# Completion waits in the Pool constant-building prologue of a two-layer fp32r graph-attention kernel

A Trainium2 kernel in raw Bass, reviewed for correctness before it was run.

## The reference

~~~python
import numpy as np
import jax
import jax.numpy as jnp
def _softmax(x, axis=-1):
    return jax.nn.softmax(x, axis=axis)
def _gelu(x):
    return jax.nn.gelu(x, approximate=True)
def _silu(x):
    return jax.nn.silu(x)
def _sigmoid(x):
    return jax.nn.sigmoid(x)
def _layernorm(x, axis=-1, eps=1e-5):
    m = jnp.mean(x, axis=axis, keepdims=True)
    v = jnp.var(x, axis=axis, keepdims=True)
    return (x - m) / jnp.sqrt(v + eps)
def _scatter_add(tgt, idx, src, axis=0):
    return tgt.at[idx].add(src)
def _segment_sum(src, seg, n):
    return jax.ops.segment_sum(src, seg, n)
kernel_name = 'mk_adj_preln_d1_adj_768_9c093e'
def setup_inputs(seed: int = 0):
    np.random.seed(seed)
    _w = jnp.asarray
    def _rec_inputs():
        import jax
        import jax.numpy as jnp
        _gk = jax.random.key(seed)
        x = -0.0004039 + 1 * jax.random.normal(jax.random.fold_in(_gk, 1), (128, 64, 768), jnp.float32)
        _a = jax.random.bernoulli(jax.random.fold_in(_gk, 2), 0.0625, (128, 64, 64))
        _af = _a.astype(jnp.float32)
        adj = _af
        return x, adj
    x, adj = _rec_inputs()
    def _L0_gnn_setup():
        import jax, jax.numpy as jnp
        import numpy as np
        B, S, H, L = (32, 512, 768, 2)
        def _layer_norm(z, a, b, eps=0.001):
            mu = jnp.mean(z, axis=-1, keepdims=True)
            sigma = jnp.std(z, axis=-1, keepdims=True, ddof=1)
            return (z - mu) / (sigma + eps) * a + b
        key = jax.random.key(seed)
        ks = jax.random.split(key, 6)
        hidden_state = jax.random.normal(ks[0], (B, S, H), dtype=jnp.float32)
        adjacency_matrix = (jax.random.uniform(ks[1], (B, S, S)) < 0.2).astype(jnp.float32)
        W_left = 0.05 * jax.random.normal(ks[2], (L, H, H), dtype=jnp.float32)
        W_right = 0.05 * jax.random.normal(ks[3], (L, H, H), dtype=jnp.float32)
        W_lin = 0.05 * jax.random.normal(ks[4], (L, H, H), dtype=jnp.float32)
        b_lin = jnp.zeros((L, H), dtype=jnp.float32)
        ln_a = jnp.ones((L, H), dtype=jnp.float32)
        ln_b = jnp.zeros((L, H), dtype=jnp.float32)
        return {'hidden_state': hidden_state, 'adjacency_matrix': adjacency_matrix, 'W_left': W_left, 'W_right': W_right, 'W_lin': W_lin, 'b_lin': b_lin, 'ln_a': ln_a, 'ln_b': ln_b}
    _L0_gnn_all = _L0_gnn_setup()
    _L0_gnn_in = {k: v for k, v in _L0_gnn_all.items() if k in ('W_left', 'W_right', 'W_lin', 'b_lin', 'ln_a', 'ln_b', )}
    del _L0_gnn_all
    return {
        "x": x,
        "adj": adj,
        "L0_gnn_W_left": _L0_gnn_in["W_left"],
        "L0_gnn_W_right": _L0_gnn_in["W_right"],
        "L0_gnn_W_lin": _L0_gnn_in["W_lin"],
        "L0_gnn_b_lin": _L0_gnn_in["b_lin"],
        "L0_gnn_ln_a": _L0_gnn_in["ln_a"],
        "L0_gnn_ln_b": _L0_gnn_in["ln_b"],
    }
def reference(x, adj, L0_gnn_W_left, L0_gnn_W_right, L0_gnn_W_lin, L0_gnn_b_lin, L0_gnn_ln_a, L0_gnn_ln_b):
    import jax
    import jax.numpy as jnp
    def _L0_gnn_ref(hidden_state, adjacency_matrix, W_left, W_right, W_lin, b_lin, ln_a, ln_b):
        import jax, jax.numpy as jnp
        import numpy as np
        B, S, H, L = (32, 512, 768, 2)
        def _layer_norm(z, a, b, eps=0.001):
            mu = jnp.mean(z, axis=-1, keepdims=True)
            sigma = jnp.std(z, axis=-1, keepdims=True, ddof=1)
            return (z - mu) / (sigma + eps) * a + b
        temper = float(np.sqrt(H))
        adj = adjacency_matrix
        adj_tri = jnp.triu(adj, k=1)
        diag_mask = jnp.triu(adj, k=0) - adj_tri
        h = hidden_state
        for l in range(L):
            m_left = jnp.einsum('bsh,oh->bso', h, W_left[l])
            m_right = jnp.einsum('bsh,oh->bso', h, W_right[l])
            u_left = jnp.einsum('bih,bjh->bij', h, m_left) / temper
            u_right = jnp.einsum('bih,bjh->bij', h, m_right) / temper
            u = u_left * adj_tri + u_left * diag_mask + u_right * jnp.swapaxes(adj_tri, 1, 2)
            delta_exp_u = jnp.exp(u) * adj
            attention = delta_exp_u / (jnp.sum(delta_exp_u, axis=2, keepdims=True) + 1e-10)
            h_lin = jnp.einsum('bsh,oh->bso', h, W_lin[l]) + b_lin[l]
            ctx = jnp.matmul(attention, h_lin)
            h = jax.nn.relu(_layer_norm(ctx, ln_a[l], ln_b[l]))
        return h
    h = jnp.maximum(_layernorm(x, axis=-1), 0.0)
    x = x + _L0_gnn_ref(h, adj, L0_gnn_W_left, L0_gnn_W_right, L0_gnn_W_lin, L0_gnn_b_lin, L0_gnn_ln_a, L0_gnn_ln_b)
    return x
_drawn_inputs = setup_inputs
def setup_inputs(seed=0):
    import zlib
    import numpy as np
    out = dict(_drawn_inputs(seed))
    spreads = {'L0_gnn_b_lin': (0.0, 0.1), 'L0_gnn_ln_a': (1.0, 0.2), 'L0_gnn_ln_b': (0.0, 0.1)}
    factors = {}
    for name, (base, spread) in spreads.items():
        noise = np.random.default_rng([zlib.crc32(name.encode()), seed]).standard_normal(out[name].shape)
        drawn = base * np.exp(spread * noise) if base else spread * noise
        out[name] = jnp.asarray(drawn.astype(out[name].dtype))
    for name, factor in factors.items():
        out[name] = (out[name] * factor).astype(out[name].dtype)
    return out
~~~

## The kernel before

This version failed with a data race:

~~~text
RaceCondition: Serialization hazard (Pool instruction with Q7 core 4 reading SBUF partitions 64-79 then Pool instruction with Q7 core 0 reading SBUF partitions 64-79): the earlier instruction is Pool instruction #12 and engine Pool is only synchronized with Pool instructions through #7 when the current instruction issues; two Q7 cores both reading, or both writing, the same 16 SBUF partitions at the same time can corrupt data and hang the Pool engine (seen on trn2 hardware). Make the Pool engine wait for the earlier instruction's completion before it issues the current one.
Earlier instruction:
I-488 :  PL TensorScalarAffineSelect out=[dt.float32@ident_set:[[128, 128], [1, 128]]] in=[R[Pool_val_1065353216_489], dt.float32@ident_set:[[128, 128], [1, 128]]] base=0 pattern=[[1, 128]] channel_multiplier=-1 compare_op=AluOpType.not_equal fill_value=nan  update:S[const_ready]++1
Current instruction:
I-493 :  PL TensorScalarAffineSelect out=[dt.bfloat16@upper_set+4096:[[64, 64], [1, 64]]] in=[R[Pool_zero], dt.bfloat16@upper_set+4096:[[64, 64], [1, 64]]] base=0 pattern=[[1, 64]] channel_multiplier=-1 compare_op=AluOpType.is_ge fill_value=nan  update:S[const_ready]++1
~~~

~~~python
from contextlib import ExitStack
import concourse.bass as bass
from concourse import mybir
F32 = mybir.dt.float32
F32R = mybir.dt.float32r
BF16 = mybir.dt.bfloat16
ALU = mybir.AluOpType
ACT = mybir.ActivationFunctionType
HI, LO = 0, 1
LEFT, RIGHT, LIN = 0, 1, 2
PASSES = ((HI, HI), (LO, HI), (HI, LO))
M_BANKS = 4
C_BANKS = 2
TILES = 4
ET_ORDER = (0, 2, 1, 3)
H_SLOTS = (0, 1, 2, 0)
LOADED_BY = {0: (0, 3), 1: (1, 1), 2: (1, 2), 3: (1, 0)}
def m_phase_steps(extra, prepare):
    steps = [("Mpart", 0, 0), ("Mpart", 1, 0), ("Mpart", 0, 1), *extra.get(0, []), ("Mpart", 1, 1), *extra.get(1, [])]
    for oc in range(1, 6):
        for k in (2 * oc, 2 * oc + 1):
            steps += [("M", k), *extra.get(k, [])]
        steps += [("S", oc - 1)]
        if oc == 3:
            steps += [("X", t, 2) for t in prepare]
        if oc == 4:
            steps += [("N", t, 2) for t in prepare]
    return steps
def weight_extras(jobs, slots):
    out = {}
    for k, names in zip(slots, jobs):
        out.setdefault(k, []).extend(("W", *n) for n in names)
    return out
def iteration_steps(has_next, norm_next, norm_after, weights_h=(), extra=None):
    w = [[("W", *n)] for n in weights_h] + [[]] * 8
    nxt = (lambda *s: list(s)) if has_next else (lambda *s: [])
    steps = [("H", 0, 0), *w[0], ("H", 0, 1), ("S", 5), *w[1], ("U", 0), ("U", 1), ("U", 2), ("U", 3),
             ("EM", 0), ("EM", 2), *nxt(("T", 0)), ("H", 1, 0), *w[2]]
    steps += [("X", 3, 1)] if norm_next else []
    steps += [("H", 1, 1), *w[3], ("ET", 0), ("ET", 2), ("EM", 1), ("EM", 3), *nxt(("adj",), ("T", 1))]
    steps += [("N", 3, 1)] if norm_next else []
    steps += [("H", 2, 0), *w[4], ("C", 0), ("ET", 1), ("ET", 3), ("H", 2, 1), *w[5], *nxt(("T", 2)),
              ("H", 3, 0), ("F", 0), ("C", 1), *w[6], ("H", 3, 1), *w[7], *nxt(("T", 3))]
    tail = {0: [("F", 1), ("C", 2)], 1: [("A",)], 2: [("F", 2), ("C", 3)], 3: [("F", 3)]}
    if not has_next:
        return steps + tail[0] + tail[2] + tail[3]
    for k, more in (extra or {}).items():
        tail[k] = tail.get(k, []) + more
    return steps + m_phase_steps(tail, (0, 1, 2) if norm_after else ())
def regions(groups):
    blocks = range(6)
    sides = [(m, b) for b in blocks for m in (LEFT, RIGHT)]
    lins = [(LIN, b) for b in blocks]
    extra = weight_extras(
        [[n] for n in sides[2:]] + [[n] for n in lins[0:3]] + [lins[3:5], lins[5:]],
        (0, 1, 2, 3, 4, 5, 6, 7, 8, 9, 7, 8, 9, 10, 11))
    start = [("X", 0, 1), ("X", 1, 1), ("X", 2, 1), ("N", 0, 1), ("T", 0), ("N", 1, 1), ("T", 1), ("N", 2, 1), ("T", 2)]
    start += [("A",), ("W", *sides[0]), ("W", *sides[1]), ("X", 3, 1), ("N", 3, 1), ("T", 3)]
    steps0 = start + m_phase_steps(extra, (0, 1, 2))
    parts = [(-1, 0, False, steps0)]
    half = groups // 2
    steady0 = iteration_steps(True, True, True)
    parts.append((0, half - 2, True, steady0))
    parts.append((half - 2, half - 1, False, iteration_steps(True, True, False)))
    extra = weight_extras([[n] for n in sides[8:]] + [[n] for n in lins], (0, 1, 3, 4, 5, 6, 7, 8, 9, 10))
    parts.append((half - 1, half, False, iteration_steps(True, False, False, sides[:8], extra)))
    parts.append((half, groups - 2, True, iteration_steps(True, False, False)))
    parts.append((groups - 2, groups - 1, False, iteration_steps(True, False, False)))
    parts.append((groups - 1, groups, False, iteration_steps(False, False, False)))
    out, at = [], 0
    for first, end, looped, steps in parts:
        jobs = [s for s in steps if s[0] in "TCW"]
        out.append((first, end, looped, steps, at, len(jobs)))
        at += len(jobs) * (end - first)
    return out
def gnn_kernel(nc, x, adj, w_left, w_right, w_lin, b_lin, ln_a, ln_b, h1, out):
    B, S, _ = adj.shape
    H = x.shape[2]
    L = w_left.shape[0]
    P = 128
    KC = H // P
    HALF = H // 2
    HC = KC // 2
    ROWS = TILES * P
    PER = B * S // ROWS
    GROUPS = L * PER
    M_JOBS = 2 * KC + 2 * TILES
    H_JOB = 2 * KC
    W_JOBS = 3 * KC
    INV_TEMPER = 1.0 / float(H) ** 0.5
    DDOF = H / (H - 1.0)
    EPS_STD, EPS_SUM, EPS_LN = 1e-3, 1e-10, 1e-5
    assert 2 * S == P and H == 2 * HALF and L == 2 and TILES == 4 and KC == 6
    PARTS = regions(GROUPS)
    weights = (w_left, w_right, w_lin)
    x_rows = x.rearrange("b s h -> (b s) h")
    out_rows = out.rearrange("b s h -> (b s) h")
    adj_group = adj.rearrange("(g t b) i j -> g (b i) t j", g=PER, t=TILES)
    with ExitStack() as ctx:
        def sb(name, shape, dt):
            return ctx.enter_context(nc.sbuf_tensor(name, shape, dt))
        def sem(name):
            return ctx.enter_context(nc.semaphore(name))
        wt = sb("wt", [P, 3, 2, KC, H], F32R)
        ht = sb("ht", [P, 2, KC, ROWS], F32R)
        mt = sb("mt", [P, 2, 2, 2, ROWS], F32R)
        hl = sb("hl", [P, 3, 2, H], F32R)
        rows = sb("rows", [P, 3, H], F32)
        side = sb("side", [P, 4, H], F32)
        vec = sb("vec", [P, 3, H], F32)
        ebd = sb("ebd", [P, 2, P], F32)
        et = sb("et", [P, TILES, 2, P], F32R)
        mask = sb("mask", [P, TILES, 2, S], F32)
        adj2 = sb("adj2", [P, TILES, 2, S], F32)
        um = sb("um", [P, 2, S], F32)
        us = sb("us", [P, TILES, S], F32)
        ident = sb("ident", [P, P], F32)
        upper = sb("upper", [P, S], BF16)
        lower = sb("lower", [P, S], BF16)
        powers = sb("powers", [P, 2], F32)
        stats = sb("stats", [P, 2, 6], F32)
        xstats = sb("xstats", [P, 2, 6], F32)
        mom = sb("mom", [P, TILES, 2], F32)
        xmom = sb("xmom", [P, TILES, 2], F32)
        col = sb("col", [P, 9, TILES], F32)
        ESUM, VAR, STD, FLOOR, DEN, SCALE, XVAR, XRSTD, XSHIFT = range(9)
        pm = ctx.enter_context(nc.psum_tensor("pm", [P, M_BANKS, 512], F32))
        pu = ctx.enter_context(nc.psum_tensor("pu", [P, TILES, 2 * P], F32))
        pc = ctx.enter_context(nc.psum_tensor("pc", [P, C_BANKS, 512], F32))
        const_base = sem("const_base")
        const_ready = sem("const_ready")
        vec_loaded = sem("vec_loaded")
        adj_loaded = sem("adj_loaded")
        x_loaded = [sem(f"x_loaded{i}") for i in range(3)]
        res_loaded = [sem(f"res_loaded{i}") for i in range(2)]
        w_loaded = [sem(f"w_loaded{i}") for i in range(4)]
        stored = [sem(f"stored{i}") for i in range(2)]
        m_full = sem("m_full")
        m_hi = sem("m_hi")
        m_clear = sem("m_clear")
        c_full = sem("c_full")
        ht_hi = sem("ht_hi")
        w_hi = sem("w_hi")
        c_clear = sem("c_clear")
        u_full = sem("u_full")
        u_masked = sem("u_masked")
        u_summed = sem("u_summed")
        e_exp = sem("e_exp")
        e_masked = sem("e_masked")
        et_full = sem("et_full")
        et_hi = sem("et_hi")
        et_clear = sem("et_clear")
        a_full = sem("a_full")
        mask_ready = sem("mask_ready")
        c_stats = sem("c_stats")
        c_moments = sem("c_moments")
        c_var = sem("c_var")
        c_floor = sem("c_floor")
        c_std = sem("c_std")
        c_den = sem("c_den")
        c_scale = sem("c_scale")
        f_centred = sem("f_centred")
        f_affine = sem("f_affine")
        f_done = sem("f_done")
        x_stats = sem("x_stats")
        x_moments = sem("x_moments")
        x_var = sem("x_var")
        x_rstd = sem("x_rstd")
        x_shift = sem("x_shift")
        x_norm = sem("x_norm")
        def ring_after(part, G, step, halves=2):
            first, _, _, steps, at, grow = part
            jobs = [s for s in steps if s[0] in "TCW"]
            return 2 * grow * (G - first) + 2 * (at + jobs.index(step)) + halves
        def tile_count(G, n, per=1):
            return 4 * per * G + per * n
        def x_load_count(G, t):
            return 32 * G + (32 if t == 3 else 16) if t in (0, 3) else 16 * G + 16
        def w_slot(G, step):
            order = [s for p in PARTS for s in p[3] if s[0] == "W"]
            layer = 0 if G < 0 else 1
            i = order.index(step, W_JOBS * layer)
            if layer == 0:
                return i, i % 4, 16 * (i // 4 + 1)
            i1 = i - W_JOBS
            used = len(range(2 + i1 % 2, W_JOBS, 4))
            return i, 2 + i1 % 2, 16 * (used + i1 // 2 + 1)
        def wait_from(engine, semaphore, value):
            if isinstance(value, int) and value <= 0:
                return
            engine.wait_ge(semaphore, value)
        def each_part(engine, walk):
            for part in PARTS:
                first, end, looped = part[:3]
                if looped:
                    with engine.Fori(first, end) as G:
                        walk(part, G)
                else:
                    walk(part, first)
        def w_order():
            return [s for p in PARTS for s in p[3] if s[0] == "W"]
        block = ctx.enter_context(nc.Block())
        @block.sync
        def _(sp):
            order = w_order()
            def load_weights(i):
                layer = i // W_JOBS
                _, mat, ob = order[i]
                slot = i % 4 if layer == 0 else 2 + (i - W_JOBS) % 2
                sp.dma_start(side[:, slot, :], weights[mat][layer, ob * P:(ob + 1) * P, :]).then_inc(w_loaded[slot], 16)
            def load_vectors(layer):
                for i, v in enumerate((b_lin, ln_a, ln_b)):
                    sp.dma_start(vec[:, i, :], v[layer:layer + 1, :].to_broadcast([P, H])).then_inc(vec_loaded, 16)
            def load_adjacency(g):
                for twin in range(2):
                    sp.dma_start(adj2[:, :, twin, :], adj_group[g]).then_inc(adj_loaded, 16)
            def load_rows(source, g, t):
                sp.dma_start(rows[:, H_SLOTS[t], :], source[bass.ds((g * TILES + t) * P, P), :]).then_inc(
                    x_loaded[H_SLOTS[t]], 16)
            def load_residual(row_tile, t):
                sp.dma_start(side[:, 2 + t % 2, :], x_rows[bass.ds(row_tile * P, P), :]).then_inc(res_loaded[t % 2], 16)
            for t in range(3):
                load_rows(x_rows, 0, t)
            for i in range(2):
                load_weights(i)
            load_adjacency(0)
            for i in range(2, 4):
                load_weights(i)
            load_vectors(0)
            def walk(part, G):
                first, end, looped, steps, _, _ = part
                layer = 1 if first >= PER else 0
                g = G - PER * layer
                for step in steps:
                    kind = step[0]
                    if kind == "T":
                        on, t = LOADED_BY[step[1]]
                        g2_first = first + 1 + on
                        if g2_first < GROUPS:
                            sp.wait_ge(c_full, ring_after(part, G, step))
                            if g2_first < PER:
                                load_rows(x_rows, G + 1 + on, t)
                            else:
                                g2 = G + 1 + on - PER
                                if first < PER:
                                    sp.wait_ge(stored[t % 2], 32 * g2 + 16 * (t // 2) + 16)
                                load_rows(h1, g2, t)
                    if kind == "adj":
                        sp.wait_ge(e_masked, tile_count(G, 4, 2))
                        nxt = 0 if first == PER - 1 else g + 1
                        load_adjacency(nxt)
                    if kind == "W":
                        i, _, _ = w_slot(first, step)
                        last = (i < W_JOBS) and i + 4 < W_JOBS or i >= W_JOBS and i + 2 < 2 * W_JOBS
                        if last:
                            sp.wait_ge(c_full, ring_after(part, G, step))
                            load_weights(i + (4 if i < W_JOBS else 2))
                        elif i >= 2 * W_JOBS - 2:
                            sp.wait_ge(c_full, ring_after(part, G, step))
                            t = (i - 2 * W_JOBS) % 2
                            load_residual(t, t)
                    if kind == "F":
                        t = step[1]
                        dest = out_rows if layer else h1
                        sp.wait_ge(f_done, tile_count(G, t + 1))
                        sp.dma_start(dest[bass.ds((g * TILES + t) * P, P), :], side[:, t % 2, :]).then_inc(stored[t % 2], 16)
                        if layer and (first < GROUPS - 1 or t < 2):
                            load_residual(g * TILES + t + 2, t)
                        if first == PER - 1 and t == 3:
                            load_vectors(1)
                    if first == PER - 2 and step == ("N", 3, 1):
                        for i in range(W_JOBS, W_JOBS + 2):
                            load_weights(i)
                if first == PER - 1:
                    for t in range(2):
                        sp.wait_ge(stored[t], 32 * PER)
            each_part(sp, walk)
            for t in range(2):
                sp.wait_ge(stored[t], 16 * 2 * GROUPS)
        @block.gpsimd
        def _(pool):
            nc.gpsimd.memset(ident[:], 0.0).then_inc(const_base, 1)
            nc.gpsimd.memset(upper[:], 1.0).then_inc(const_base, 1)
            nc.gpsimd.memset(lower[:], 1.0).then_inc(const_base, 1)
            nc.gpsimd.memset(ebd[:], 0.0).then_inc(const_ready, 1)
            nc.gpsimd.memset(powers[:, 0:1], 0.5).then_inc(const_ready, 1)
            nc.gpsimd.memset(powers[:, 1:2], -0.5).then_inc(const_ready, 1)
            pool.wait_ge(const_base, 3)
            nc.gpsimd.affine_select(out=ident[:], in_=ident[:], compare_op=ALU.not_equal, fill=1.0, base=0,
                                    pattern=[[1, P]], channel_multiplier=-1).then_inc(const_ready, 1)
            for b in range(2):
                nc.gpsimd.affine_select(out=upper[b * S:(b + 1) * S, :], in_=upper[b * S:(b + 1) * S, :],
                                        compare_op=ALU.is_ge, fill=0.0, base=0,
                                        pattern=[[1, S]], channel_multiplier=-1).then_inc(const_ready, 1)
                nc.gpsimd.affine_select(out=lower[b * S:(b + 1) * S, :], in_=lower[b * S:(b + 1) * S, :],
                                        compare_op=ALU.is_gt, fill=0.0, base=0,
                                        pattern=[[-1, S]], channel_multiplier=1).then_inc(const_ready, 1)
            pool.wait_ge(const_ready, 8)
            def walk(part, G):
                first, end, looped, steps, _, _ = part
                for step in steps:
                    kind = step[0]
                    if kind == "C":
                        t = step[1]
                        pool.wait_ge(c_var, tile_count(G, t + 1))
                        nc.gpsimd.tensor_tensor(col[:, STD, t:t + 1], col[:, VAR, t:t + 1], powers[:, 0:1],
                                                ALU.pow).then_inc(c_std, 1)
                    if kind == "X":
                        t = step[1]
                        pool.wait_ge(x_var, tile_count(G + step[2], t + 1))
                        nc.gpsimd.tensor_tensor(col[:, XRSTD, t:t + 1], col[:, XVAR, t:t + 1], powers[:, 1:2],
                                                ALU.pow).then_inc(x_rstd, 1)
            each_part(pool, walk)
        @block.tensor
        def _(pe):
            pe.wait_ge(const_ready, 8)
            def transposes(part, G, step, source):
                for half in range(2):
                    pe.wait_ge(c_clear, ring_after(part, G, step, half - 1) + C_BANKS)
                    for j in range(HC):
                        kc = half * HC + j
                        last = nc.tensor.transpose(pc[:, half, j * P:(j + 1) * P], source[:, kc * P:(kc + 1) * P], ident[:])
                    last.then_inc(c_full, 1)
            def project(k, c0, c1):
                oc, side_ = k // 2, k % 2
                n = 0
                for kc in range(KC):
                    for a, b in PASSES:
                        last = nc.tensor.matmul(pm[:, k % M_BANKS, c0:c1], wt[:, side_, a, kc, oc * P:(oc + 1) * P],
                                                ht[:, b, kc, c0:c1], start=(n == 0), stop=(n == 3 * KC - 1))
                        n += 1
                return last
            def walk(part, G):
                first, end, looped, steps, _, _ = part
                N = G + 1
                fresh = first in (-1, PER - 1)
                for step in steps:
                    kind = step[0]
                    if kind == "T":
                        t = step[1]
                        if first + 1 < PER:
                            pe.wait_ge(x_norm, tile_count(N, t + 1))
                        else:
                            pe.wait_ge(x_loaded[H_SLOTS[t]], x_load_count(N, t))
                        transposes(part, G, step, rows[:, H_SLOTS[t], :])
                    elif kind == "W":
                        _, slot, count = w_slot(first, step)
                        pe.wait_ge(w_loaded[slot], count)
                        transposes(part, G, step, side[:, slot, :])
                    elif kind in ("M", "Mpart"):
                        k = step[1]
                        if kind == "M" or step[2] == 0:
                            pe.wait_ge(m_clear, M_JOBS * N + k - M_BANKS + 1 + M_BANKS)
                        if fresh and (kind == "M" or step[2] == 0):
                            pe.wait_ge(c_clear, ring_after(part, G, ("W", k % 2, k // 2)) + C_BANKS)
                        if kind == "M":
                            project(k, 0, ROWS).then_inc(m_full, 1)
                        elif step[2] == 0:
                            pe.wait_ge(c_clear, ring_after(part, G, ("T", 1)) + C_BANKS)
                            project(k, 0, ROWS // 2)
                        else:
                            pe.wait_ge(c_clear, ring_after(part, G, ("T", 3)) + C_BANKS)
                            project(k, ROWS // 2, ROWS).then_inc(m_full, 1)
                    elif kind == "S":
                        oc = step[1]
                        Q = G if oc == KC - 1 else N
                        pe.wait_ge(m_clear, M_JOBS * Q + 2 * oc + 2 + M_BANKS)
                        if oc == 0:
                            pe.wait_ge(mask_ready, 3 * N + 3)
                        for t in range(TILES):
                            for n, (a, b) in enumerate(PASSES):
                                last = nc.tensor.matmul(
                                    pu[:, t, :], ht[:, a, oc, t * P:(t + 1) * P],
                                    mt[:, oc % 2, b, :, t * P:(t + 1) * P],
                                    start=(oc == 0 and n == 0 and t % 2 == 0),
                                    stop=(oc == KC - 1 and n == 2), skip_group_check=True)
                            if oc == KC - 1 and t % 2 == 1:
                                last.then_inc(u_full, 1)
                    elif kind == "H":
                        t, half = step[1:]
                        j = H_JOB + 2 * t + half
                        pe.wait_ge(m_clear, M_JOBS * G + j - M_BANKS + 1 + M_BANKS)
                        n = 0
                        for kc in range(KC):
                            for a, b in PASSES:
                                last = nc.tensor.matmul(
                                    pm[:, j % M_BANKS, 0:HALF], ht[:, a, kc, t * P:(t + 1) * P],
                                    wt[:, LIN, b, kc, half * HALF:(half + 1) * HALF],
                                    start=(n == 0), stop=(n == 3 * KC - 1))
                                n += 1
                        last.then_inc(m_full, 1)
                    elif kind == "ET":
                        t = step[1]
                        p = ET_ORDER.index(t)
                        pe.wait_ge(e_masked, tile_count(G, p + 1, 2))
                        if p >= 2:
                            pe.wait_ge(et_clear, tile_count(G, p - 1))
                        nc.tensor.transpose(pu[:, t, 0:P], ebd[:, t // 2, :], ident[:]).then_inc(et_full, 1)
                    elif kind == "A":
                        pe.wait_ge(adj_loaded, 32 * N + 32)
                        wait_from(pe, et_clear, tile_count(N, 0))
                        for t in range(TILES):
                            last = nc.tensor.transpose(pu[:, t, 0:P], adj2[:, t, :, :].rearrange("p a b -> p (a b)"), ident[:])
                        last.then_inc(a_full, 1)
                    elif kind == "C":
                        t = step[1]
                        pe.wait_ge(et_clear, tile_count(G, ET_ORDER.index(t) + 1))
                        pe.wait_ge(m_clear, M_JOBS * G + H_JOB + 2 * t + 2 + M_BANKS)
                        for half in range(2):
                            pe.wait_ge(c_clear, ring_after(part, G, step, half - 1) + C_BANKS)
                            for n, (a, b) in enumerate(PASSES):
                                last = nc.tensor.matmul(
                                    pc[:, half, 0:HALF], et[:, t, a, :],
                                    hl[:, H_SLOTS[t], b, half * HALF:(half + 1) * HALF], start=(n == 0), stop=(n == 2))
                            last.then_inc(c_full, 1)
                    if kind == "W" and step == [s for s in steps if s[0] == "W"][-1]:
                        pe.wait_ge(c_clear, ring_after(part, G, step) + C_BANKS)
            each_part(pe, walk)
        @block.scalar
        def _(act):
            def walk(part, G):
                first, end, looped, steps, _, _ = part
                N = G + 1
                layer = 1 if first >= PER else 0
                for step in steps:
                    kind = step[0]
                    if kind in ("T", "W"):
                        for half in range(2):
                            act.wait_ge(c_full, ring_after(part, G, step, half + 1))
                            src = pc[:, half, 0:HALF].rearrange("p (c n) -> p c n", c=HC)
                            if kind == "T":
                                t = step[1]
                                dst = ht[:, HI, half * HC:(half + 1) * HC, t * P:(t + 1) * P]
                                nc.scalar.copy(dst, src).then_inc(ht_hi, 1)
                            else:
                                mat, ob = step[1:]
                                dst = wt[:, mat, HI, half * HC:(half + 1) * HC, ob * P:(ob + 1) * P]
                                nc.scalar.copy(dst, src).then_inc(w_hi, 1)
                    elif kind == "M" or kind == "Mpart" and step[2] == 1:
                        k = step[1]
                        act.wait_ge(m_full, M_JOBS * N + k + 1)
                        nc.scalar.copy(mt[:, k // 2 % 2, HI, k % 2, :], pm[:, k % M_BANKS, :]).then_inc(m_hi, 1)
                    elif kind == "H":
                        t, half = step[1:]
                        j = H_JOB + 2 * t + half
                        act.wait_ge(m_full, M_JOBS * G + j + 1)
                        nc.scalar.copy(hl[:, H_SLOTS[t], HI, half * HALF:(half + 1) * HALF],
                                       pm[:, j % M_BANKS, 0:HALF]).then_inc(m_hi, 1)
                    elif kind == "U":
                        t = step[1]
                        act.wait_ge(u_summed, tile_count(G, t + 1))
                        nc.scalar.activation(us[:, t, :], us[:, t, :], ACT.Exp, scale=INV_TEMPER).then_inc(e_exp, 1)
                    elif kind == "ET":
                        t = step[1]
                        act.wait_ge(et_full, tile_count(G, ET_ORDER.index(t) + 1))
                        nc.scalar.copy(et[:, t, HI, :], pu[:, t, 0:P]).then_inc(et_hi, 1)
                    elif kind == "N":
                        t = step[1]
                        act.wait_ge(x_shift, tile_count(G + step[2], t + 1))
                        row = rows[:, H_SLOTS[t], :]
                        nc.scalar.activation(row, row, ACT.Relu, bias=col[:, XSHIFT, t:t + 1],
                                             scale=col[:, XRSTD, t:t + 1]).then_inc(x_norm, 1)
                    elif kind == "F" and layer == 0:
                        t = step[1]
                        act.wait_ge(f_affine, tile_count(G, t + 1))
                        nc.scalar.activation(side[:, t % 2, :], side[:, t % 2, :], ACT.Relu).then_inc(f_done, 1)
            each_part(act, walk)
        @block.vector
        def _(dve):
            nc.vector.memset(um[:, 0, 0:1], 0.0).then_inc(m_clear, M_BANKS)
            nc.vector.memset(um[:, 1, 0:1], 0.0).then_inc(c_clear, C_BANKS)
            dve.wait_ge(const_ready, 8)
            def wait_alone(semaphore, value):
                dve.wait_ge(semaphore, value)
                nc.vector.memset(um[:, 0, 0:1], 0.0)
            def low_part(dst, src, hi):
                return nc.vector.tensor_tensor(dst, src, hi.bitcast(F32), ALU.subtract)
            def walk(part, G):
                first, end, looped, steps, _, _ = part
                N = G + 1
                layer = 1 if first >= PER else 0
                for step in steps:
                    kind = step[0]
                    if kind in ("T", "W"):
                        for half in range(2):
                            src = pc[:, half, 0:HALF].rearrange("p (c n) -> p c n", c=HC)
                            if kind == "T":
                                t = step[1]
                                dve.wait_ge(ht_hi, tile_count(N, t, 2) + half + 1)
                                at = (slice(half * HC, (half + 1) * HC), slice(t * P, (t + 1) * P))
                                op = low_part(ht[:, LO, at[0], at[1]], src, ht[:, HI, at[0], at[1]])
                            else:
                                mat, ob = step[1:]
                                dve.wait_ge(w_hi, 2 * w_slot(first, step)[0] + half + 1)
                                at = (slice(half * HC, (half + 1) * HC), slice(ob * P, (ob + 1) * P))
                                op = low_part(wt[:, mat, LO, at[0], at[1]], src, wt[:, mat, HI, at[0], at[1]])
                            op.then_inc(c_clear, 1)
                    elif kind == "M" or kind == "Mpart" and step[2] == 1:
                        k = step[1]
                        dve.wait_ge(m_hi, M_JOBS * N + k + 1)
                        low_part(mt[:, k // 2 % 2, LO, k % 2, :], pm[:, k % M_BANKS, :],
                                 mt[:, k // 2 % 2, HI, k % 2, :]).then_inc(m_clear, 1)
                    elif kind == "H":
                        t, half = step[1:]
                        j = H_JOB + 2 * t + half
                        dve.wait_ge(m_hi, M_JOBS * G + j + 1)
                        at = slice(half * HALF, (half + 1) * HALF)
                        low_part(hl[:, H_SLOTS[t], LO, at], pm[:, j % M_BANKS, 0:HALF],
                                 hl[:, H_SLOTS[t], HI, at]).then_inc(m_clear, 1)
                    elif kind == "A":
                        dve.wait_ge(a_full, N + 1)
                        nc.vector.tensor_tensor(mask[:, :, 0, :], adj2[:, :, 0, :],
                                                upper[:].unsqueeze(1).to_broadcast([P, TILES, S]),
                                                ALU.mult).then_inc(mask_ready, 1)
                        for b in range(2):
                            own = slice(b * S, (b + 1) * S)
                            nc.vector.tensor_tensor(mask[own, :, 1, :], pu[own, :, own],
                                                    lower[own, :].unsqueeze(1).to_broadcast([S, TILES, S]),
                                                    ALU.mult).then_inc(mask_ready, 1)
                    elif kind == "U":
                        t = step[1]
                        dve.wait_ge(u_full, 2 * G + t // 2 + 1)
                        if t == 0:
                            dve.wait_ge(mask_ready, 3 * G + 3)
                        scores = pu[:, t, :].rearrange("p (m j) -> p m j", m=2)
                        for b in range(2):
                            own = slice(b * S, (b + 1) * S)
                            nc.vector.tensor_tensor(um[own, :, :], scores[own, :, own], mask[own, t, :, :],
                                                    ALU.mult).then_inc(u_masked, 1)
                        dve.wait_ge(u_masked, tile_count(G, t + 1, 2))
                        nc.vector.tensor_tensor(us[:, t, :], um[:, 0, :], um[:, 1, :], ALU.add).then_inc(u_summed, 1)
                    elif kind == "EM":
                        t = step[1]
                        p = ET_ORDER.index(t)
                        dve.wait_ge(e_exp, tile_count(G, t + 1))
                        if p >= 2:
                            dve.wait_ge(et_full, tile_count(G, p - 1))
                        for b in range(2):
                            own = slice(b * S, (b + 1) * S)
                            nc.vector.tensor_tensor_reduce(
                                out=ebd[own, t // 2, own], in0=us[own, t, :], in1=adj2[own, t, 0, :], scale=1.0,
                                scalar=0.0, op0=ALU.mult, op1=ALU.add,
                                accum_out=col[own, ESUM, t:t + 1]).then_inc(e_masked, 1)
                    elif kind == "ET":
                        t = step[1]
                        dve.wait_ge(et_hi, tile_count(G, ET_ORDER.index(t) + 1))
                        low_part(et[:, t, LO, :], pu[:, t, 0:P], et[:, t, HI, :]).then_inc(et_clear, 1)
                    elif kind == "C":
                        t = step[1]
                        if t == 0:
                            dve.wait_ge(vec_loaded, 48 * (layer + 1))
                        wait_from(dve, stored[t % 2], 32 * G + 16 * (t // 2))
                        dve.wait_ge(e_masked, tile_count(G, ET_ORDER.index(t) + 1, 2))
                        for half in range(2):
                            at = slice(half * HALF, (half + 1) * HALF)
                            dve.wait_ge(c_full, ring_after(part, G, step, half + 1))
                            nc.vector.scalar_tensor_tensor(
                                out=side[:, t % 2, at], in0=vec[:, 0, at], scalar=col[:, ESUM, t:t + 1],
                                in1=pc[:, half, 0:HALF], op0=ALU.mult, op1=ALU.add).then_inc(c_clear, 1)
                        nc.vector.tensor_scalar(col[:, FLOOR, t:t + 1], col[:, ESUM, t:t + 1], EPS_SUM, EPS_STD,
                                                ALU.add, ALU.mult).then_inc(c_floor, 1)
                        for half in range(2):
                            dve.wait_ge(c_clear, ring_after(part, G, step, half + 1) + C_BANKS)
                            nc.vector.bn_stats(stats[:, half, :], side[:, t % 2, half * HALF:(half + 1) * HALF]
                                               ).then_inc(c_stats, 1)
                        wait_alone(c_stats, tile_count(G, t + 1, 2))
                        nc.vector.bn_aggr(mom[:, t, :], stats[:].rearrange("p a b -> p (a b)")).then_inc(c_moments, 1)
                        dve.wait_ge(c_moments, tile_count(G, t + 1))
                        nc.vector.tensor_scalar(col[:, VAR, t:t + 1], mom[:, t, 1:2], DDOF, None,
                                                ALU.mult).then_inc(c_var, 1)
                    elif kind == "F":
                        t = step[1]
                        n = tile_count(G, t + 1)
                        row = side[:, t % 2, :]
                        nc.vector.scalar_tensor_tensor(out=row, in0=row, scalar=mom[:, t, 0:1], in1=vec[:, 1, :],
                                                       op0=ALU.subtract, op1=ALU.mult).then_inc(f_centred, 1)
                        dve.wait_ge(c_std, n)
                        dve.wait_ge(c_floor, n)
                        nc.vector.tensor_tensor(col[:, DEN, t:t + 1], col[:, STD, t:t + 1], col[:, FLOOR, t:t + 1],
                                                ALU.add).then_inc(c_den, 1)
                        dve.wait_ge(c_den, n)
                        nc.vector.reciprocal(col[:, SCALE, t:t + 1], col[:, DEN, t:t + 1]).then_inc(c_scale, 1)
                        dve.wait_ge(c_scale, n)
                        dve.wait_ge(f_centred, n)
                        nc.vector.scalar_tensor_tensor(out=row, in0=row, scalar=col[:, SCALE, t:t + 1],
                                                       in1=vec[:, 2, :], op0=ALU.mult, op1=ALU.add).then_inc(f_affine, 1)
                        if layer:
                            dve.wait_ge(f_affine, n)
                            dve.wait_ge(res_loaded[t % 2], 32 * (G - PER) + 16 * (t // 2) + 16)
                            nc.vector.scalar_tensor_tensor(out=row, in0=row, scalar=0.0, in1=side[:, 2 + t % 2, :],
                                                           op0=ALU.max, op1=ALU.add).then_inc(f_done, 1)
                    elif kind == "X":
                        t = step[1]
                        X = G + step[2]
                        dve.wait_ge(x_loaded[H_SLOTS[t]], x_load_count(X, t))
                        for half in range(2):
                            nc.vector.bn_stats(xstats[:, half, :],
                                               rows[:, H_SLOTS[t], half * HALF:(half + 1) * HALF]).then_inc(x_stats, 1)
                        wait_alone(x_stats, tile_count(X, t + 1, 2))
                        nc.vector.bn_aggr(xmom[:, t, :], xstats[:].rearrange("p a b -> p (a b)")).then_inc(x_moments, 1)
                        dve.wait_ge(x_moments, tile_count(X, t + 1))
                        nc.vector.tensor_scalar(col[:, XVAR, t:t + 1], xmom[:, t, 1:2], EPS_LN, None,
                                                ALU.add).then_inc(x_var, 1)
                    elif kind == "N":
                        t = step[1]
                        X = G + step[2]
                        dve.wait_ge(x_rstd, tile_count(X, t + 1))
                        nc.vector.scalar_tensor_tensor(out=col[:, XSHIFT, t:t + 1], in0=xmom[:, t, 0:1], scalar=-1.0,
                                                       in1=col[:, XRSTD, t:t + 1], op0=ALU.mult,
                                                       op1=ALU.mult).then_inc(x_shift, 1)
            each_part(dve, walk)
_INS = ["x", "adj", "L0_gnn_W_left", "L0_gnn_W_right", "L0_gnn_W_lin", "L0_gnn_b_lin", "L0_gnn_ln_a", "L0_gnn_ln_b"]
def kernel(**inputs):
    import numpy as _np
    import concourse.bacc as _bacc
    from concourse import mybir as _mybir
    from concourse.bass_utils import run_bass_kernel_spmd as _run
    nc = _bacc.Bacc("TRN2", target_bir_lowering=False, num_devices=1)
    arrays, args = {}, []
    for name in _INS:
        a = _np.ascontiguousarray(inputs[name])
        arrays[f"in_{name}_dram"] = a
        args.append(nc.dram_tensor(f"in_{name}_dram", a.shape, _mybir.dt.from_np(a.dtype), kind="ExternalInput").ap())
    shape = inputs["x"].shape
    h1 = nc.dram_tensor("h1_dram", (shape[0] * shape[1], shape[2]), _mybir.dt.float32, kind="Internal").ap()
    out = nc.dram_tensor("out_0_dram", shape, _mybir.dt.float32, kind="ExternalOutput").ap()
    gnn_kernel(nc, *args, h1, out)
    r = _run(nc, [arrays], core_ids=[0])
    return r.results[0]["out_0_dram"]
~~~

## The change

The Pool engine builds an identity matrix and the upper and lower triangular masks with `affine_select`, and the half-height selects on partitions 64-127 run on other Q7 cores than the full-height ones. The change makes Pool wait for each earlier constant instruction's own `const_ready` increment before issuing the next select, so no two cores work on the same 16 partitions at once. The two `wait_ge(const_ready, 8)` gates on PE and DVE keep their meaning. The rest of the kernel, with hi/lo three-pass matmuls over 32 groups in two layers, is unchanged.

~~~diff
--- before.py
+++ after.py
@@ -285,16 +285,18 @@
             nc.gpsimd.memset(ebd[:], 0.0).then_inc(const_ready, 1)
             nc.gpsimd.memset(powers[:, 0:1], 0.5).then_inc(const_ready, 1)
             nc.gpsimd.memset(powers[:, 1:2], -0.5).then_inc(const_ready, 1)
             pool.wait_ge(const_base, 3)
+            pool.wait_ge(const_ready, 3)
             nc.gpsimd.affine_select(out=ident[:], in_=ident[:], compare_op=ALU.not_equal, fill=1.0, base=0,
                                     pattern=[[1, P]], channel_multiplier=-1).then_inc(const_ready, 1)
             for b in range(2):
-                nc.gpsimd.affine_select(out=upper[b * S:(b + 1) * S, :], in_=upper[b * S:(b + 1) * S, :],
-                                        compare_op=ALU.is_ge, fill=0.0, base=0,
+                own = slice(b * S, (b + 1) * S)
+                pool.wait_ge(const_ready, 4 + 2 * b)
+                nc.gpsimd.affine_select(out=upper[own, :], in_=upper[own, :], compare_op=ALU.is_ge, fill=0.0, base=0,
                                         pattern=[[1, S]], channel_multiplier=-1).then_inc(const_ready, 1)
-                nc.gpsimd.affine_select(out=lower[b * S:(b + 1) * S, :], in_=lower[b * S:(b + 1) * S, :],
-                                        compare_op=ALU.is_gt, fill=0.0, base=0,
+                pool.wait_ge(const_ready, 5 + 2 * b)
+                nc.gpsimd.affine_select(out=lower[own, :], in_=lower[own, :], compare_op=ALU.is_gt, fill=0.0, base=0,
                                         pattern=[[-1, S]], channel_multiplier=1).then_inc(const_ready, 1)
             pool.wait_ge(const_ready, 8)
             def walk(part, G):
                 first, end, looped, steps, _, _ = part
~~~

## The check

The check is the build for the chip, then a run in the instruction-level simulator with its race detector on. The run must end, and the outputs must be finite and agree with the reference within bounds. The ways it can end:

A. it passes
B. a data race: two accesses to the same memory (SBUF, PSUM or DRAM) that nothing orders, a PSUM bank conflict among them
C. a semaphore race: a wait that different increments can meet, or an increment or clear that is not ordered with a wait and can change what the wait sees
D. deadlock or hang: instructions wait on each other for ever, whether the build finds the cycle, the simulator stops, or the run times out
E. NaN or inf turns up in an output or on the way
F. wrong values: finite, but they differ from the reference by more than the check allows
G. a read of memory that was never written or still holds another tile's data, or an access out of bounds
H. the build refuses the kernel: no space, an operand or instruction that the hardware rules do not allow, or a check of the builder such as low-precision accumulation
I. the chip stops the program with an error

## The review, before the run

**Pool prologue.** Three memsets raise `const_base` to 3, and three more raise `const_ready` to 3. `pool.wait_ge(const_ready, 3)` therefore covers all six.
- `ident` makes it 4. For b=0 the waits are 4 and 5, leaving 6; for b=1 they are 6 and 7, leaving 8.
- Each value can be met only by the instruction just before it, and no wait exceeds what has been issued.
- The reported pair, `ident` on core 4 and `upper[64:128]` on core 0, now has two completed waits between it.
- After the final wait for 8, the Pool `tensor_tensor` calls span 128 partitions, so every core stays on its own slice.

**PSUM.** The layout is `pm` 4 banks, `pu` 2, `pc` 2.
- `pm`: job J waits `m_clear >= J+1` with 4 pre-credited, so job J-4 is evacuated. `M_JOBS` is 20, a multiple of 4, so the H and M banks line up across groups.
- `pc`: half h waits for true clears >= J-1, so the previous user of that bank is done. For `T` and `W` jobs DVE clears only after `ht_hi` or `w_hi`, so ACT has read too.
- `pu`: of the `S` matmuls, only those of t=0 and t=2 set `start`, which clears the `has_written` bits of the whole bank. The first matmuls of t=1 and t=3 then overwrite. `A` waits `et_clear >= 4N`, `S 0` waits `mask_ready >= 3N+3`, and `ET` waits `e_masked`, which follows all U reads. ET 1 and ET 3 wait for ET 0 and ET 2 to clear.

**SBUF reuse.**
- `hl` slot 0 is shared by t=0 and t=3. C 0 precedes H 3 on PE, and ACT's copy waits `m_full`.
- `mt` has two slots. S(oc-2) precedes project(2·oc) on PE.
- `ht` tile t is overwritten after H t and S 5.
- `ebd`: EM 1 and EM 3 wait `et_full` 4G+1 and 4G+2.
- `side` 0/1: DVE waits `stored` at 32G+16(t//2). `side` 2/3 pass from weights to residuals after `c_full` of W 34 and W 35.

**DMA counts.** `PER` is 16 and `GROUPS` is 32.
- Slot 0 of `rows` gets two loads per group (32G+16, 32G+32); the other slots get one.
- Layer-1 weights in slots 2/3 start at 16·(4+0+1)=80, matching four earlier loads each.
- `h1` reads in groups 14 and 15 wait on the specific `stored` count. Later ones follow the `32 * PER` wait.
- `vec_loaded` (48, 96) and `adj_loaded` (32N+32) wait for every DMA in flight on them.
- `f_done` changes producer from ACT to DVE at layer 1. `vec_loaded >= 96` depends on SP having seen `f_done >= 64`, so the increments are ordered.

**Deadlock.** All engines walk one step list. Every wait checked names the same or an earlier step: T 0 loads tile 3 before X 3, and F t's store precedes C t+2.

**Same-engine DVE reads.** `um`, `stats`, `mom`, `DEN`, `SCALE` and `side` each have a semaphore wait between producer and reader. The `um` rewrite in the next U is only write-after-read on an in-order engine.

**Numerics.** About 1.6% of rows have no neighbour. For those the context is 0, variance is 0 and `FLOOR` is 1e-13. Scale 1e13 times 0, plus `ln_b`, matches the reference. `DDOF`, the bias times `ESUM` and the transposed lower mask match the formula. Scores are of order 1, so exp is safe.

**Operands.** The diff adds no new operand form, and the preceding version built and began simulating.

**Least trust.** The old run stopped in the prologue, so that failure shows nothing about the main pipeline under the race detector. The weakest spots there are the `um` reuse with `wait_alone`'s scratch memset, and the layer hand-over in group 15.

A 72%, B 11%, C 4%, D 4%, E 1%, F 4%, G 1%, H 2%, I 1%

Forecast: A.

## The result

The version failed with a data race.

~~~text
RaceCondition: Single-core race (core 0)
WRITE(um) without proper synchronization with prior op READ(um) which is DVE instruction #108, but this WRITE is only synchronized with DVE instructions through #107.
Prior Instruction I-5810 : DVE TensorTensor wait:S[u_masked]>=R[DVE_tmp_5807] out=[dt.float32@us_set:[[256, 128], [1, 64]]] in=[dt.float32@um_set:[[128, 128], [1, 64]], dt.float32@um_set+64:[[128, 128], [1, 64]]] op=AluOpType.add  update:S[u_summed]++1
Current Instruction I-5812 : DVE TensorTensor wait:S[u_full]>=R[DVE_tmp_5795] out=[dt.float32@um_set:[[128, 64], [1, 128]]] in=[dt.float32@pu_set+256:[[1024, 64], [128, 2], [1, 64]], dt.float32@mask_set+128:[[512, 64], [1, 128]]] op=AluOpType.mult  update:S[u_masked]++1
~~~

## The repair

A later version passed the same check. Against the failing version:

~~~diff
--- before.py
+++ after.py
@@ -164,6 +164,7 @@
         f_done = sem("f_done")
         x_stats = sem("x_stats")
         x_moments = sem("x_moments")
+        x_eps = sem("x_eps")
         x_var = sem("x_var")
         x_rstd = sem("x_rstd")
         x_shift = sem("x_shift")
@@ -472,9 +473,6 @@
             nc.vector.memset(um[:, 0, 0:1], 0.0).then_inc(m_clear, M_BANKS)
             nc.vector.memset(um[:, 1, 0:1], 0.0).then_inc(c_clear, C_BANKS)
             dve.wait_ge(const_ready, 8)
-            def wait_alone(semaphore, value):
-                dve.wait_ge(semaphore, value)
-                nc.vector.memset(um[:, 0, 0:1], 0.0)
             def low_part(dst, src, hi):
                 return nc.vector.tensor_tensor(dst, src, hi.bitcast(F32), ALU.subtract)
             def walk(part, G):
@@ -524,6 +522,7 @@
                         dve.wait_ge(u_full, 2 * G + t // 2 + 1)
                         if t == 0:
                             dve.wait_ge(mask_ready, 3 * G + 3)
+                        wait_from(dve, u_summed, tile_count(G, t))
                         scores = pu[:, t, :].rearrange("p (m j) -> p m j", m=2)
                         for b in range(2):
                             own = slice(b * S, (b + 1) * S)
@@ -559,13 +558,14 @@
                             nc.vector.scalar_tensor_tensor(
                                 out=side[:, t % 2, at], in0=vec[:, 0, at], scalar=col[:, ESUM, t:t + 1],
                                 in1=pc[:, half, 0:HALF], op0=ALU.mult, op1=ALU.add).then_inc(c_clear, 1)
-                        nc.vector.tensor_scalar(col[:, FLOOR, t:t + 1], col[:, ESUM, t:t + 1], EPS_SUM, EPS_STD,
-                                                ALU.add, ALU.mult).then_inc(c_floor, 1)
+                        wait_from(dve, c_moments, tile_count(G, t))
                         for half in range(2):
                             dve.wait_ge(c_clear, ring_after(part, G, step, half + 1) + C_BANKS)
                             nc.vector.bn_stats(stats[:, half, :], side[:, t % 2, half * HALF:(half + 1) * HALF]
                                                ).then_inc(c_stats, 1)
-                        wait_alone(c_stats, tile_count(G, t + 1, 2))
+                        dve.wait_ge(c_stats, tile_count(G, t + 1, 2))
+                        nc.vector.tensor_scalar(col[:, FLOOR, t:t + 1], col[:, ESUM, t:t + 1], EPS_SUM, EPS_STD,
+                                                ALU.add, ALU.mult).then_inc(c_floor, 1)
                         nc.vector.bn_aggr(mom[:, t, :], stats[:].rearrange("p a b -> p (a b)")).then_inc(c_moments, 1)
                         dve.wait_ge(c_moments, tile_count(G, t + 1))
                         nc.vector.tensor_scalar(col[:, VAR, t:t + 1], mom[:, t, 1:2], DDOF, None,
@@ -595,13 +595,16 @@
                         t = step[1]
                         X = G + step[2]
                         dve.wait_ge(x_loaded[H_SLOTS[t]], x_load_count(X, t))
+                        wait_from(dve, x_moments, tile_count(X, t))
                         for half in range(2):
                             nc.vector.bn_stats(xstats[:, half, :],
                                                rows[:, H_SLOTS[t], half * HALF:(half + 1) * HALF]).then_inc(x_stats, 1)
-                        wait_alone(x_stats, tile_count(X, t + 1, 2))
+                        dve.wait_ge(x_stats, tile_count(X, t + 1, 2))
+                        nc.vector.memset(col[:, XVAR, t:t + 1], EPS_LN).then_inc(x_eps, 1)
                         nc.vector.bn_aggr(xmom[:, t, :], xstats[:].rearrange("p a b -> p (a b)")).then_inc(x_moments, 1)
                         dve.wait_ge(x_moments, tile_count(X, t + 1))
-                        nc.vector.tensor_scalar(col[:, XVAR, t:t + 1], xmom[:, t, 1:2], EPS_LN, None,
+                        dve.wait_ge(x_eps, tile_count(X, t + 1))
+                        nc.vector.tensor_tensor(col[:, XVAR, t:t + 1], xmom[:, t, 1:2], col[:, XVAR, t:t + 1],
                                                 ALU.add).then_inc(x_var, 1)
                     elif kind == "N":
                         t = step[1]
~~~

## Which parts matter

Each of these was run through the same check:

- only the part of the repair at lines 167 to 167 (from `x_var = sem("x_var")`) of the failing version: failed with a data race, as before
- only the part of the repair at lines 527 to 527 (from `scores = pu[:, t, :].rearrange("p (m j) -> p m j", m=2)`) of the failing version: passed the check
- only the part of the repair at lines 562 to 563 (from `nc.vector.tensor_scalar(col[:, FLOOR, t:t + 1], col[:, ESUM, t:t + 1],`) of the failing version: failed with a data race, as before
- only the part of the repair at lines 568 to 568 (from `wait_alone(c_stats, tile_count(G, t + 1, 2))`) of the failing version: failed with a data race, as before

## Why

**The fault.** `um` is one scratch buffer, `[P, 2, S]`, reused by all four `U` steps. Each `U` writes it in two half-height multiplies and waits on `u_masked`. It then reads both planes in `nc.vector.tensor_tensor(us[:, t, :], um[:, 0, :], um[:, 1, :], ALU.add).then_inc(u_summed, 1)`. The next `U` begins with `dve.wait_ge(u_full, 2 * G + t // 2 + 1)` and overwrites `um`. No DVE wait before that overwrite covers the add; only ACT waits on `u_summed`.

**The message.** The flagged write reads `pu_set+256` and `mask_set+128`, which is t=1 from partition 0, so it is U 1's b=0 multiply. The prior read writes `us_set` without an offset, which is t=0, so it is U 0's add.

Counting DVE instructions, with waits left out and the first as #1:
- Two initial memsets, then the region before group 0. There the X steps give 7×5=35, N 7, T 4×2=8, A 3, W 18×2=36 and M 12. The total is 103.
- Group 0: H 0 0 and H 0 1 are #104 and #105, U 0's multiplies are #106 and #107, and its add is #108.

The add's own wait, `u_masked >= 8G+2` = 2, proves #106 and #107 complete. That is "only synchronized with DVE instructions through #107". U 1's `u_full` value is 2G+1, the same as U 0's, so it adds nothing. `u_full` is raised by PE in S 5, which does not depend on the add.

U 1 to U 2 and U 2 to U 3 have the same gap. The wait for `u_full` 2G+2 in U 2 also comes from PE alone. The failing run stopped before them.

**What removes it.** The line that matters is `wait_from(dve, u_summed, tile_count(G, t))`. For U 1 in group 0 it waits for 1, which only U 0's add provides. Alone, it passed the check. It is a real completion wait between reader and overwriter, so it orders the accesses and does not merely hide them.

At t=0 it waits for 4G. That trip was already ordered: ACT's exp for t=3 waits `u_summed`, and DVE later waits for ACT through `e_exp`.

**What does not matter.** Three parts were tried alone and failed with a data race as before: the `x_eps` semaphore, the `c_moments` wait put in the place of the first `FLOOR`, and the `wait_alone` replacement in `C` that carries the new `FLOOR`. The `c_moments` wait repeats one DVE has already made in the preceding `C`. Removing the `wait_alone` definition and rewriting `X` were not run alone. They are not needed, since the one-line part passed with `wait_alone`'s memset on `um` still in place.

The Pool change did its work: this run got past the prologue without the earlier hazard.

**Not settled.** The count assumes waits are not numbered. It reproduces 108 exactly, but no run prints the DVE numbering, and the earlier Pool message gives #12 to the seventh Pool instruction of the block, so on Pool more than these is counted.

## On a chip

Probably no harm: by the Trainium skill's VectorE page ("DVE Perf Modes"), an instruction whose PSUM input starts in another quadrant than the last PSUM input is held until all earlier Vector instructions finish. U 1's b=0 multiply reads `pu` at quadrant 0 after U 0's b=1 multiply read it at quadrant 2, so it would be held behind the add. That rule is itself called a model there, the page's measured same-engine hazard is read-after-write, and no chip run is shown.

## The review in hindsight

The review found the exact pair and dismissed it: "The `um` rewrite in the next U is only write-after-read on an in-order engine." It assumed, without checking, that the race detector accepts program order on one engine as ordering a write after a read. It then listed `um` reuse among the weakest spots, but gave B only 11%.

The code showed the gap. Searching for waits on `u_summed` finds only `act.wait_ge(u_summed, tile_count(G, t + 1))`. Between U 0's add and U 1's multiply, DVE meets one wait, `u_full` at 2G+1, already satisfied for U 0. The previous tool message also judged Pool by which instructions it was "only synchronized with", and did not let issue order count; it concerned different Q7 cores, so for DVE it was a hint and not a proof.

Its other suspects, `wait_alone`'s scratch memset and the layer hand-over in group 15, were not faults in this check: the one-line repair passed with both unchanged. The review's conclusion on the Pool prologue was right, since the run went past it, though the reported pair has three waits between it (4, 5 and 6), not two. It was also right that the earlier failure said nothing about the main pipeline.

## What to carry to other kernels

For every scratch buffer reused on one engine, find the wait that proves its last reader complete before the next write; in this check, program order on DVE did not count for a write after a read. A semaphore that the reader raises but only another engine waits on is a sign of the gap, unless a wait on that other engine's result comes before the overwrite. When a repair clears a race in a prologue, treat all code after it as unchecked.
